# A change to a kernel

A Trainium2 kernel in raw Bass for eight cores. Each change is traced through the code before it is run; then its result is given, and at the end why.

## The inputs

From the reference program:

~~~python
kernel_name = 'mk_sandwich_d1_jaxref_2048_3e9a0f'
def setup_inputs(seed: int = 0):
    np.random.seed(seed)
    _w = jnp.asarray
    def _L0_attn_setup():
        import jax, jax.numpy as jnp
        import numpy as np
        B, T, D_MODEL = (4, 2048, 2048)
        NUM_HEADS, HEAD_SIZE = (16, 128)
        MODEL_SIZE = 2048
        key = jax.random.key(seed)
        ks = jax.random.split(key, 9)
        s = 0.02 / np.sqrt(D_MODEL)
        so = 0.02 / np.sqrt(NUM_HEADS * HEAD_SIZE)
        return {'query': jax.random.normal(ks[0], (B, T, D_MODEL), jnp.float32), 'w_q': jax.random.normal(ks[1], (D_MODEL, NUM_HEADS * HEAD_SIZE), jnp.float32) * s, 'b_q': jnp.zeros((NUM_HEADS * HEAD_SIZE,), jnp.float32), 'w_k': jax.random.normal(ks[2], (D_MODEL, NUM_HEADS * HEAD_SIZE), jnp.float32) * s, 'b_k': jnp.zeros((NUM_HEADS * HEAD_SIZE,), jnp.float32), 'w_v': jax.random.normal(ks[3], (D_MODEL, NUM_HEADS * HEAD_SIZE), jnp.float32) * s, 'b_v': jnp.zeros((NUM_HEADS * HEAD_SIZE,), jnp.float32), 'w_o': jax.random.normal(ks[4], (NUM_HEADS * HEAD_SIZE, MODEL_SIZE), jnp.float32) * so, 'b_o': jnp.zeros((MODEL_SIZE,), jnp.float32)}
    _L0_attn_in = _L0_attn_setup()
    def _L0_ffn_setup():
        import jax, jax.numpy as jnp
        import numpy as np
        ZERO_POINT = 128.0
        def _dequant(wq, scale):
            return (wq.astype(jnp.float32) - ZERO_POINT) * scale[:, None]
        key = jax.random.key(seed)
        ks = jax.random.split(key, 7)
        H, I = (2048, 8192)
        B, S = (2, 2048)
        hidden_state = jax.random.normal(ks[0], (B, S, H), dtype=jnp.float32)
        gate_w = jax.random.randint(ks[1], (I, H), 0, 256, dtype=jnp.int32)
        up_w = jax.random.randint(ks[2], (I, H), 0, 256, dtype=jnp.int32)
        down_w = jax.random.randint(ks[3], (H, I), 0, 256, dtype=jnp.int32)
        gate_scale = jax.random.uniform(ks[4], (I,), dtype=jnp.float32) * 0.02
        up_scale = jax.random.uniform(ks[5], (I,), dtype=jnp.float32) * 0.02
        down_scale = jax.random.uniform(ks[6], (H,), dtype=jnp.float32) * 0.02
        return {'hidden_state': hidden_state, 'gate_w': gate_w, 'gate_scale': gate_scale, 'up_w': up_w, 'up_scale': up_scale, 'down_w': down_w, 'down_scale': down_scale}
    _L0_ffn_in = _L0_ffn_setup()
    _d = {
        "L0_attn_query": _L0_attn_in["query"],
        "L0_attn_w_q": _L0_attn_in["w_q"],
        "L0_attn_b_q": _L0_attn_in["b_q"],
        "L0_attn_w_k": _L0_attn_in["w_k"],
        "L0_attn_b_k": _L0_attn_in["b_k"],
        "L0_attn_w_v": _L0_attn_in["w_v"],
        "L0_attn_b_v": _L0_attn_in["b_v"],
        "L0_attn_w_o": _L0_attn_in["w_o"],
        "L0_attn_b_o": _L0_attn_in["b_o"],
        "L0_ffn_gate_w": _L0_ffn_in["gate_w"],
        "L0_ffn_gate_scale": _L0_ffn_in["gate_scale"],
        "L0_ffn_up_w": _L0_ffn_in["up_w"],
        "L0_ffn_up_scale": _L0_ffn_in["up_scale"],
        "L0_ffn_down_w": _L0_ffn_in["down_w"],
        "L0_ffn_down_scale": _L0_ffn_in["down_scale"],
    }
    _x0 = _d["L0_attn_query"]
    _d["L0_attn_query"] = jax.random.normal(jax.random.fold_in(jax.random.key(seed), 1), (8, 4096, 2048), dtype=_x0.dtype)
    del _x0
    return _d
~~~

## The kernel

This version passes the check below. Parts that the changes do not touch are left out, as marked.

~~~python
import numpy as np
from contextlib import ExitStack
import concourse.bass as bass
import concourse.mybir as mybir
from concourse.bass_utils import run_bass_kernel_spmd
F32 = mybir.dt.float32
BF16 = mybir.dt.bfloat16
I32 = mybir.dt.int32
AF = mybir.ActivationFunctionType
ALU = mybir.AluOpType
AX = mybir.AxisListType
T = 4096
D = 2048
NH = 16
FF = 8192
NC = D // 128
NI = FF // 128
NG = T // 512
NT = T // 128
NS = NH * NG
EPS = 1e-5
QSCALE = float(1.0 / np.sqrt(128.0))
SHIFT = 35.0
NCONV = 384
NB = 8
LN_EXP = "natural_log_exp_and_others"
def units(s):
    return 2 * (s % NG) + 2 if 0 <= s < NS else 0
UBASE = [0]
for _s in range(NS):
    UBASE.append(UBASE[-1] + units(_s))
NU = UBASE[NS]
PACE = [(0, 2.3), (5, 3.32), (11, 4.35), (19, 5.35), (72, 10.3)]
PACE_END = [(0, 2.3), (5, 3.32), (11, 4.35), (19, 5.35), (28, 6.3), (40, 7.3), (54, 8.3),
            (72, 8.4)]
def begun(h, t):
    pace = PACE_END if h == NH - 1 else PACE
    for (t0, f0), (t1, f1) in zip(pace, pace[1:]):
        if t <= t1:
            return NG * h + f0 + (f1 - f0) * (t - t0) / (t1 - t0)
def filler_block(p):
    out = []
    if p == 0:
        for i in range(4):
            out += [("TR", i, 0), ("TR", i, 1)]
    kqv = [(k, p, dc) for k in "KQV" for dc in range(NC)] if p < NS else [("", p, 0)]
    for n, f in enumerate(kqv):
        if p >= 1:
            if n == 0:
                out.append(("RQ", p - 1))
            if n == 4 or p == NS:
                out.append(("SR", p - 1))
            if n == 6 or p == NS:
                out.append(("VT", p - 1))
            if n == 10 or p == NS:
                out.append(("MH", p - 1))
        if n == 20:
            out.append(("SK", p))
        if n == 28:
            out.append(("NK", p))
        if n == 32:
            out.append(("RK", p))
        if n == 36:
            out.append(("SQ", p))
        if n == 44:
            out.append(("NQ", p))
        if p < NS:
            out.append(f)
        if p < NG - 1 and n % 6 == 2:
            i = 4 * (p + 1) + n // 12
            out.append(("TR", i, n // 6 % 2))
    return out
def deal():
    line = []
    for p in range(NS + 1):
        blk = filler_block(p)
        line += [(p + 0.25 * k / len(blk) if p == NS else p + k / len(blk), f)
                 for k, f in enumerate(blk)]
    out = {-1: [[]]}
    early = set()
    due = []
    def put(sl, f):
        if f in early:
            return
        if f in due:
            due.remove(f)
        elif due and f[0] in ("VT", "L", "NQ", "NK", "TR"):
            early.add(due[0])
            sl.append(due.pop())
        sl.append(f)
        if f[0] in ("NK", "NQ"):
            due.append(("R" + f[0][1], f[1]))
# ... lines 93 to 96 left out
    cv = 0
    for s in range(NS):
        h, g = s // NG, s % NG
        n_slots = units(s)
        out[s] = []
        for n in range(n_slots):
            sl = []
            if n == 1 and s >= 1:
                put(sl, ("L", s - 1))
            goal = begun(h, g * g + g + n + 1)
            while at < len(line) and line[at][0] < goal:
                put(sl, line[at][1])
                at += 1
            if n == min(2, n_slots - 1) and s >= 1:
                sl.append(("OB", s - 1))
            u = UBASE[s] + n
            while cv < NCONV and u >= 46 and cv * 1092 < (u - 46) * NCONV:
                sl.append(("CV", cv))
                cv += 1
            out[s].append(sl)
    out[NS] = [[("L", NS - 1), ("OB", NS - 1)]]
    return out
SLOTS = deal()
STEPS = list(range(-1, NS + 1))
IN_ORDER = [f for s in STEPS for sl in SLOTS[s] for f in sl]
ITEM = {}
# ... lines 123 to 125 left out
MISC = {}
for _f in IN_ORDER:
    if _f[0] in ("VT", "L", "NQ", "NK", "TR"):
        MISC[_f] = len(MISC)
MISC_AT = {j: f for f, j in MISC.items()}
XBUF = [i % 3 if i < 27 else (i - 27) % 2 for i in range(NT)]
XUSE = [XBUF[:i].count(XBUF[i]) for i in range(NT)]
XPREV = [max([j for j in range(i) if XBUF[j] == XBUF[i]], default=None) for i in range(NT)]
def build():
    nc = bass.Bass("TRN2", target_bir_lowering=False)
    def dram(name, shape, dt, kind):
        return nc.dram_tensor(name, shape, dt, kind=kind).ap()
# ... lines 138 to 140 left out
    bq_h = dram("bq", [128, NH], F32, "ExternalInput")
    bk_h = dram("bk", [128, NH], F32, "ExternalInput")
    bv_h = dram("bv", [128, NH], F32, "ExternalInput")
# ... lines 144 to 147 left out
    gs_h = dram("gs", [128, NI], F32, "ExternalInput")
    us_h = dram("us", [128, NI], F32, "ExternalInput")
    ds_h = dram("ds", [D], F32, "ExternalInput")
# ... lines 151 to 157 left out
    def conv_ends(k):
        if k < 256:
            ic, r = k // 4, k % 4
            a, b = (wgi_h, wg_h) if r < 2 else (wui_h, wu_h)
            lo = 8 * (r % 2)
            return a[ic][:, lo:lo + 8, :], b[ic][:, lo:lo + 8, :], (8, 128)
        m = k - 256
        c, q, r = m // 32, (m // 2) % 16, m % 2
        return (wdi_h[c][q][:, 2 * r:2 * r + 2, :], wd_h[c][q][:, 2 * r:2 * r + 2, :],
                (2, 512))
    ctx = ExitStack()
    with ctx:
        E = ctx.enter_context
        base = [16512]
        def region(size):
            at = base[0]
            base[0] += size
            return at
        XT = region(131072)
        KV = region(20480)
        QB = region(3072)
        VB = region(2048)
        WB = region(16384)
        ST = region(12288)
        CV = region(4096)
        PB = region(6144)
        AC = region(4096)
        HL = region(2048)
        OR = region(2048)
        LR = region(2048)
        OB = region(2048)
        SQ = region(2048)
        def sb(name, free, dt, at):
            return nc.alloc_sbuf_tensor_at(name, [128] + list(free), dt, offset=at)
        def small(name, n, dt=F32):
            size = n * (2 if dt == BF16 else 4)
            return sb(name, [n], dt, region((size + 31) // 32 * 32))
# ... lines 195 to 208 left out
        ob = [sb(f"ob{i}", [512], BF16, OB + 1024 * i) for i in range(2)]
        sqq = sb("sqq", [512], BF16, SQ)
        sqk = sb("sqk", [512], BF16, SQ + 1024)
        xin = [sb(f"xin{i}", [D], F32, at) for i, at in
               enumerate((ST, ST + 8192, XT + 16384 * 7 + 8192))]
        xn_a = [sb(f"xn{i}", [D], BF16, XT + 16384 * 7 + 4096 * i) for i in range(2)]
        xn_b = sb("xnb", [D], BF16, KV + 8 * 1024)
        wo_t = sb("wo_t", [NH, D], BF16, XT)
        og = [sb(f"og{i}", [NH, 512], BF16, XT + 65536 + 16384 * i) for i in range(2)]
        bo_t = sb("bo_t", [D], F32, XT + 98304)
        xr = [sb(f"xr{i}", [D], F32, XT + 98304 + 8192 * (1 + i)) for i in range(2)]
        osb = [sb("osb0", [D], F32, XT + 98304 + 24576), sb("osb1", [D], F32, KV)]
        x1t = [sb(f"x1t{i}", [D], F32, KV + 8192 * (1 + i)) for i in range(2)]
# ... lines 222 to 227 left out
        ds_t = sb("ds_t", [D], F32, XT + 90112)
        wdp = [sb(f"wdp{i}", [4, 512], BF16, XT + 98304 + 4096 * i) for i in range(8)]
        dsb = [sb(f"dsb{i}", [D], F32, KV + 8192 * i) for i in range(4)]
        XB = [PB, KV + 32768]
# ... lines 232 to 235 left out
        FS = KV + 49152
        st4 = sb("st4", [4, 24], F32, FS)
        mv4 = sb("mv4", [4, 2], F32, FS + 512)
        lt4 = sb("lt4", [4], F32, FS + 544)
        rs4 = sb("rs4", [4], F32, FS + 576)
        nm4 = sb("nm4", [4], F32, FS + 608)
        ident = small("ident", 128, BF16)
        mask2 = small("mask2", 256, BF16)
        ones = small("ones", 128, BF16)
        ioi = sb("ioi", [128], I32, ST)
        ioj = sb("ioj", [128], I32, ST + 512)
        eps_t = small("eps_t", 1)
        zero_t = small("zero_t", 1)
        bq_t = small("bq_t", NH)
        bk_t = small("bk_t", NH)
        bv_t = small("bv_t", NH)
        gs_t = small("gs_t", NI)
        us_t = small("us_t", NI)
        st_t = small("st", 96)
        sc = small("sc", 25)
        def cell(n):
            return sc[:, n:n + 1]
# ... lines 258 to 263 left out
        ps_s = [E(nc.psum_tensor(f"ps_s{n}", [128, 1024], F32)) for n in range(2)]
        ps_o = E(nc.psum_tensor("ps_o", [128, 512], F32))
        ps_m = E(nc.psum_tensor("ps_m", [128, 512], F32))
        ps_r = [E(nc.psum_tensor(f"ps_r{n}", [128, 512], F32)) for n in range(2)]
# ... lines 268 to 272 left out
        def sem(name):
            return E(nc.semaphore(name))
        const = sem("const")
        io_rdy = sem("io_rdy")
        cst_ld = sem("cst_ld")
        pe_s, pe_pv, pe_it, pe_ms = sem("pe_s"), sem("pe_pv"), sem("pe_it"), sem("pe_ms")
        pe_w, pe_tr = sem("pe_w"), sem("pe_tr")
# ... lines 280 to 282 left out
        ac_rl, ac_rs, ac_xn, ac_cv = sem("ac_rl"), sem("ac_rs"), sem("ac_xn"), sem("ac_cv")
# ... lines 284 to 306 left out
        ds_ld = sem("ds_ld")
        xb_ld = [sem(f"xb_ld{n}") for n in range(2)]
        xs_ld = [sem(f"xs_ld{n}") for n in range(4)]
        out_st = [sem(f"out_st{n}") for n in range(4)]
        block = E(nc.Block())
        def xn_of(t):
            return xn_a[t % 2] if t < 28 else xn_b
        def wi_of(kind, p):
            return 3 * (p // NG) + "KQV".index(kind)
        def xs_slot(b, tt):
            if b < NB - 1:
                return 2 * (b % 2) + tt % 2
            return 2 * ((b + tt // 2) % 2) + tt % 2
        XS_USE = {}
# ... lines 321 to 324 left out
        def bset(k):
            return bank[0:4] if k % 2 == 0 else bank[4:8]
        @block.tensor
        def _(t):
            def score(u, s, n):
# ... lines 330 to 336 left out
                k0 = s - g
                def key(kt):
                    return kb[(k0 + kt // 4) % 10][:, kt % 4 * 128:kt % 4 * 128 + 128]
                if n < 2 * g:
# ... lines 341 to 365 left out
                def val(kt):
                    return vb[(k0 + kt // 4) % 10][:, kt % 4 * 128:kt % 4 * 128 + 128]
# ... lines 368 to 401 left out
            def filler(f):
                kind = f[0]
                if kind in "KQV":
                    _, p, dc = f
                    j = ITEM[f[:2]]
                    wi = wi_of(kind, p)
                    if dc == 0:
                        if j >= 2:
                            t.wait_ge(ac_ev, j - 1)
                        if p % NG == 0:
                            t.wait_ge(w_ld[wi % 4], 16 * (wi // 4 + 1))
                        if p < NG and kind == "K":
                            t.wait_ge(ac_tx, 4 * p + 4)
                            t.wait_ge(dv_ev, 4 * p + 4)
                    ins = t.matmul(ps_r[j % 2][:], lhsT=wb[wi % 4][:, dc, :],
                                   rhs=xT[p % NG][:, dc, :],
                                   start=(dc == 0), stop=(dc == NC - 1))
                    if dc == NC - 1:
                        ins.then_inc(pe_it, 1)
                elif kind == "TR":
                    _, i, half = f
                    t.wait_ge(ac_xn, i + 1)
                    misc_free(f)
                    for c in range(8):
                        lo = (8 * half + c) * 128
                        ins = t.transpose(ps_mb[:, 128 * c:128 * c + 128],
                                          xn_of(i)[:, lo:lo + 128], ident[:])
                    ins.then_inc(pe_ms, 1)
                elif kind == "VT":
                    q = f[1]
                    misc_free(f)
                    t.wait_ge(ac_ev, ITEM[("V", q)] + 1)
                    for c in range(4):
                        ins = t.transpose(ps_mb[:, 128 * c:128 * c + 128],
                                          vT[q % 2][:, 128 * c:128 * c + 128], ident[:])
                    ins.then_inc(pe_ms, 1)
                elif kind == "L":
                    misc_free(f)
                    t.wait_ge(dv_hl, f[1] + 1)
                    t.matmul(ps_m[:], lhsT=ones[:], rhs=hi_t[:], start=True, stop=False)
                    ins = t.matmul(ps_m[:], lhsT=ones[:], rhs=lo_t[:],
                                   start=False, stop=True)
                    ins.then_inc(pe_ms, 1)
                elif kind == "NK":
                    misc_free(f)
                    t.wait_ge(dv_sq, 2 * f[1] + 1)
                    ins = t.matmul(ps_m[:], lhsT=ones[:], rhs=sqk[:], start=True, stop=True)
                    ins.then_inc(pe_ms, 1)
                elif kind == "NQ":
                    misc_free(f)
                    t.wait_ge(dv_sq, 2 * f[1] + 2)
                    ins = t.matmul(ps_m[:], lhsT=ones[:], rhs=sqq[:], start=True, stop=True)
                    ins.then_inc(pe_ms, 1)
# ... lines 455 to 470 left out
            def o_tr(i):
                t.wait_ge(ac_x2, i + 1)
                for half in range(2):
                    r = 2 * i + half
                    if r >= 2:
                        t.wait_ge(ac_tr, r - 1)
                    for c in range(8):
                        lo = (8 * half + c) * 128
                        ins = t.transpose(ps_rb[half][:, 128 * c:128 * c + 128],
                                          xn2[i % 2][:, lo:lo + 128], ident[:])
                    ins.then_inc(pe_tr, 1)
# ... lines 482 to 498 left out
            for b in range(NB):
# ... lines 500 to 523 left out
                for c in range(4):
                    bk4 = bset(b + c + 1)
                    for icq in range(16):
                        di = (4 * b + c) * 16 + icq
                        t.wait_ge(wd_ld[di % 8], 16 * (di // 8 + 1))
                        for kk in range(4):
                            ic = 4 * icq + kk
                            if c == 0 and ic in (0, 62, 63):
                                t.wait_ge(dv_h, b * NI + max(ic + 1, 62))
                            for tt in range(4):
                                if ic == 0:
                                    if c == 1:
                                        t.wait_ge(dv_h, (b + 1) * NI)
                                    elif c >= 2:
                                        t.wait_ge(dv_d, 4 * (4 * b + c - 2) + tt + 1)
# ... lines 539 to 548 left out
        def _(a):
            def rstd(n, c, seen):
                a.wait_ge(dv_ag, seen)
                a.activation(out=rs_c[c], in_=mv[c][:, 1:2], func=AF.Ln, bias=eps_t[:],
                             scale=1.0).then_inc(ac_rl, 1)
                a.wait_ge(ac_rl, n)
                a.activation(out=rs_c[c], in_=rs_c[c], func=AF.Exp, bias=zero_t[:],
                             scale=-0.5).then_inc(ac_rs, 1)
            def ln_rstd(i):
                if i >= 2:
                    a.wait_ge(ac_xn, i - 1)
                rstd(i + 1, i % 2, i + 1)
            def ln_apply(i):
                a.wait_ge(dv_nm, i + 1)
                if 2 <= i < 28:
                    a.wait_ge(pe_ms, MISC[("TR", i - 2, 1)] + 1)
                elif i > 28:
                    a.wait_ge(pe_ms, MISC[("TR", i - 1, 1)] + 1)
                a.activation(out=xn_of(i)[:], in_=xin[XBUF[i]][:], func=AF.Identity,
                             bias=nm_c[i % 2], scale=rs_c[i % 2]).then_inc(ac_xn, 1)
            def exp(u, s, n):
                g = s % NG
                a.wait_ge(pe_s, u + 1)
                if u >= 3:
                    a.wait_ge(pe_pv, u - 2)
                    a.wait_ge(dv_l, u - 2)
                if n == 0:
                    a.wait_ge(dv_mh, s + 1)
                w = 256 if n == 2 * g + 1 else 1024
                a.activation(out=pb[u % 3][:, 0:w], in_=ps_s[u % 2][:, 0:w], func=AF.Exp,
                             bias=mh_c[s % 4], scale=1.0).then_inc(ac_exp, 1)
            def oraw_out(s):
                a.wait_ge(pe_pv, UBASE[s + 1])
                if s >= 1:
                    a.wait_ge(dv_ob, s)
                a.copy(out=oraw[:], in_=ps_o[:]).then_inc(ac_or, 1)
            def filler(f):
                kind = f[0]
                if kind == "TR":
                    _, i, half = f
                    if half == 0:
                        p, lo = i // 4, i % 4 * 128
                        a.wait_ge(pe_ms, MISC[f] + 1)
                        a.copy(out=xT[p][:, 0:8, lo:lo + 128],
                               in_=ps_mb.rearrange("p (c t) -> p c t", t=128)
                               ).then_inc(ac_tx, 1)
                    elif i + 1 < NT:
                        ln_rstd(i + 1)
                        ln_apply(i + 1)
                elif kind in "KQV":
                    if f[2] == NC - 1:
                        p = f[1]
                        h = p // NG
                        j = ITEM[f[:2]]
                        a.wait_ge(pe_it, j + 1)
                        src = ps_r[j % 2][:]
                        if kind == "Q":
                            if p >= 3:
                                a.wait_ge(dv_sq, 2 * (p - 3) + 2)
                            a.activation(out=qb[p % 3][:], in_=src, func=AF.Identity,
                                         bias=bq_t[:, h:h + 1], scale=QSCALE
# ... lines 610 to 618 left out
                elif kind == "VT":
                    q = f[1]
                    a.wait_ge(pe_ms, MISC[f] + 1)
                    a.copy(out=vb[q % 10][:], in_=ps_mb[:, 0:512]).then_inc(ac_vt, 1)
                elif kind == "SR":
# ... lines 624 to 630 left out
                elif kind == "L":
                    s = f[1]
                    a.wait_ge(pe_ms, MISC[f] + 1)
                    a.activation(out=lr[:], in_=ps_m[:], func=AF.Ln, bias=zero_t[:],
                                 scale=1.0).then_inc(ac_ln, 1)
# ... lines 636 to 641 left out
                    if k >= 2:
                        a.wait_ge(c_st[0], 16 * (k // 2))
                    a.activation(out=cvt[0][:], in_=stg[k % 3][:], func=AF.Copy,
                                 bias=-128.0, scale=1.0).then_inc(ac_cv, 1)
            a.preload_act_table_set(LN_EXP)
            a.wait_ge(const, 1)
            ln_rstd(0)
            ln_apply(0)
            for s in STEPS:
                for n, sl in enumerate(SLOTS[s]):
                    if 0 <= s < NS:
                        u = UBASE[s] + n
                        if n == 0 and s >= 1:
                            oraw_out(s - 1)
# ... lines 656 to 665 left out
            def o_norm(i):
                if i >= 1:
                    a.wait_ge(ac_on, i)
                rstd(NT + 2 * i + 1, 2, NT + 2 * i + 1)
                a.wait_ge(dv_nm, NT + 2 * i + 1)
                a.activation(out=osb[i % 2][:], in_=osb[i % 2][:], func=AF.Identity,
                             bias=nm_c[2], scale=rs_c[2]).then_inc(ac_on, 1)
            def x_norm(i):
                if i >= 1:
                    a.wait_ge(ac_x2, i)
                rstd(NT + 2 * i + 2, 3, NT + 2 * i + 2)
                a.wait_ge(dv_nm, NT + 2 * i + 2)
                if i >= 2:
                    a.wait_ge(pe_tr, 2 * i - 2)
                a.activation(out=xn2[i % 2][:], in_=x1t[i % 2][:], func=AF.Identity,
                             bias=nm_c[3], scale=rs_c[3]).then_inc(ac_x2, 1)
            def x_take(i):
                if i >= 2:
                    a.wait_ge(x2_st[i % 2], 16 * (i // 2))
                for half in range(2):
                    a.wait_ge(pe_tr, 2 * i + half + 1)
                    a.copy(out=x2t[i % 2][:, 1024 * half:1024 * half + 1024],
                           in_=ps_rb[half]).then_inc(ac_tr, 1)
# ... lines 689 to 693 left out
            def block_rstd(b):
                a.preload_act_table_set(LN_EXP)
                a.wait_ge(dv_a4, 4 * b + 4)
                if b >= 1:
                    a.wait_ge(ac_ap, 4 * b)
                a.activation(out=lt4[:], in_=mv4[:, :, 1], func=AF.Ln, bias=eps_t[:],
                             scale=1.0).then_inc(ac_rl, 1)
                a.wait_ge(ac_rl, 3 * NT + b + 1)
                a.activation(out=rs4[:], in_=lt4[:], func=AF.Exp, bias=zero_t[:],
                             scale=-0.5).then_inc(ac_r4, 1)
                a.preload_act_table(AF.Silu)
            def block_norm(b, tt):
                a.wait_ge(dv_n4, b + 1)
                a.activation(out=dsb[tt][:], in_=dsb[tt][:], func=AF.Identity,
                             bias=nm4[:, tt:tt + 1], scale=rs4[:, tt:tt + 1]
                             ).then_inc(ac_ap, 1)
# ... lines 710 to 731 left out
        def _(v):
            def ln_stats(i):
                v.wait_ge(x_ld[XBUF[i]], 16 * (XUSE[i] + 1))
                if i >= 2:
                    v.wait_ge(dv_nm, i - 1)
                for c in range(4):
                    ins = v.bn_stats(out=stats[i % 2][:, 6 * c:6 * c + 6],
                                     in_=xin[XBUF[i]][:, 512 * c:512 * c + 512])
                ins.then_inc(dv_st, 1)
                v.wait_ge(dv_st, i + 1)
                v.bn_aggr(out=mv[i % 2], in_=stats[i % 2]).then_inc(dv_ag, 1)
            def nmr(n, c):
                v.wait_ge(ac_rs, n)
                v.scalar_tensor_tensor(out=nm_c[c], in0=mv[c][:, 0:1], scalar=-1.0,
                                       in1=rs_c[c], op0=ALU.mult, op1=ALU.mult
                                       ).then_inc(dv_nm, 1)
            def row_sum(u, s, n):
# ... lines 749 to 777 left out
                else:
                    v.wait_ge(dv_mk, 2 * s + 2)
                    v.wait_ge(dv_l, u)
                    v.tensor_tensor(out=acc[:, 256:512], in0=acc[:, 256:512],
                                    in1=p[:, 0:256], op=ALU.add).then_inc(dv_l, 1)
            def row_fold(s):
                v.wait_ge(dv_l, UBASE[s + 1])
                v.tensor_tensor(out=acc[:, 0:512], in0=acc[:, 0:512],
                                in1=acc[:, 512:1024], op=ALU.add).then_inc(dv_t, 1)
                v.wait_ge(dv_t, 3 * s + 2)
                if s >= 1:
                    v.wait_ge(pe_ms, MISC[("L", s - 1)] + 1)
                v.tensor_copy(out=hi_t[:], in_=acc[:, 0:512]).then_inc(dv_t, 1)
                v.wait_ge(dv_t, 3 * s + 3)
                v.tensor_tensor(out=lo_t[:], in0=acc[:, 0:512], in1=hi_t[:],
                                op=ALU.subtract).then_inc(dv_hl, 1)
            def mask(u, s, n):
                p = pb[u % 3]
                v.wait_ge(ac_exp, u + 1)
                if n == 2 * (s % NG):
                    v.tensor_tensor(out=p[:, 512:768], in0=p[:, 512:768], in1=mask2[:],
                                    op=ALU.mult)
                v.tensor_tensor(out=p[:, 0:128], in0=p[:, 0:128], in1=mask2[:, 0:128],
                                op=ALU.mult).then_inc(dv_mk, 1)
            def bound(q):
                v.wait_ge(ac_sq, q + 1)
                v.tensor_scalar(out=mh_c[q % 4], in0=bb_c, scalar1=-1.01, scalar2=SHIFT,
                                op0=ALU.mult, op1=ALU.add).then_inc(dv_mh, 1)
            def o_out(s):
                v.wait_ge(ac_lr, s + 1)
                v.wait_ge(ac_or, s + 1)
                if s >= 2:
                    v.wait_ge(o_st[s % 2], 16 * (s // 2))
                v.tensor_tensor(out=ob[s % 2][:], in0=oraw[:], in1=lr[:], op=ALU.mult
                                ).then_inc(dv_ob, 1)
            def filler(f):
                kind = f[0]
                if kind == "TR":
                    _, i, half = f
                    if half == 0:
                        if i + 1 < NT:
                            ln_stats(i + 1)
                    else:
                        p, lo = i // 4, i % 4 * 128
                        v.wait_ge(pe_ms, MISC[f] + 1)
                        v.tensor_copy(out=xT[p][:, 8:16, lo:lo + 128],
                                      in_=ps_mb.rearrange("p (c t) -> p c t", t=128)
                                      ).then_inc(dv_ev, 1)
                        if i + 1 < NT:
                            nmr(i + 2, (i + 1) % 2)
                elif kind == "SK":
                    p = f[1]
                    v.wait_ge(ac_ev, ITEM[("K", p)] + 1)
                    if p >= 1:
                        v.wait_ge(pe_ms, MISC[("NK", p - 1)] + 1)
                    v.tensor_tensor(out=sqk[:], in0=kb[p % 10][:], in1=kb[p % 10][:],
                                    op=ALU.mult).then_inc(dv_sq, 1)
                elif kind == "SQ":
                    p = f[1]
                    v.wait_ge(ac_ev, ITEM[("Q", p)] + 1)
                    if p >= 1:
                        v.wait_ge(pe_ms, MISC[("NQ", p - 1)] + 1)
                    v.tensor_tensor(out=sqq[:], in0=qb[p % 3][:], in1=qb[p % 3][:],
                                    op=ALU.mult).then_inc(dv_sq, 1)
                elif kind == "RK":
                    p = f[1]
                    v.wait_ge(pe_ms, MISC[("NK", p)] + 1)
                    if p >= 1:
                        v.wait_ge(dv_pr, p)
# ... lines 847 to 854 left out
                elif kind == "RQ":
                    p = f[1]
                    v.wait_ge(pe_ms, MISC[("NQ", p)] + 1)
                    v.tensor_reduce(out=nq_c, in_=ps_m[:], axis=AX.X, op=ALU.max
                                    ).then_inc(dv_nq, 1)
# ... lines 860 to 877 left out
            v.memset(eps_t[:], EPS)
            v.memset(zero_t[:], 0.0)
            v.memset(ones[:], 1.0)
            v.wait_ge(io_rdy, 1)
            v.tensor_tensor(out=ident[:], in0=ioj[:], in1=ioi[:], op=ALU.is_equal)
            v.tensor_tensor(out=mask2[:, 0:128], in0=ioj[:], in1=ioi[:], op=ALU.is_ge)
            v.tensor_tensor(out=mask2[:, 128:256], in0=ioj[:], in1=ioi[:], op=ALU.is_ge)
            v.wait_ge(cst_ld, 80)
            v.tensor_scalar(out=bq_t[:], in0=bq_t[:], scalar1=QSCALE, scalar2=None,
                            op0=ALU.mult, op1=ALU.bypass).then_inc(const, 1)
            ln_stats(0)
            nmr(1, 0)
            for s in STEPS:
                for n, sl in enumerate(SLOTS[s]):
                    if 0 <= s < NS:
                        u = UBASE[s] + n
                        row_sum(u, s, n)
                        if n + 1 < units(s):
                            if n + 1 >= 2 * (s % NG):
                                mask(u + 1, s, n + 1)
                        else:
                            if s + 1 < NS and (s + 1) % NG == 0:
                                mask(u + 1, s + 1, 0)
                            row_fold(s)
                    for f in sl:
                        filler(f)
                if s == -1:
                    mask(0, 0, 0)
            def o_evac(i, n):
                w = 4 * i + n
                v.wait_ge(pe_w, w + 1)
                if n == 0 and i >= 1:
                    v.wait_ge(dv_ag, NT + 2 * i - 1)
# ... lines 911 to 923 left out
            def x1_add(i):
                v.wait_ge(ac_on, i + 1)
                v.wait_ge(xr_ld[i % 2], 16 * (i // 2 + 1))
                if i >= 2:
                    v.wait_ge(x1_st[i % 2], 16 * (i // 2))
                    v.wait_ge(ac_x2, i - 1)
                v.tensor_tensor(out=x1t[i % 2][:], in0=osb[i % 2][:], in1=xr[i % 2][:],
                                op=ALU.add).then_inc(dv_x1, 1)
            def x1_stats(i):
                v.wait_ge(dv_x1, i + 1)
                if i >= 1:
                    v.wait_ge(dv_nm, NT + 2 * i)
                for c in range(4):
                    ins = v.bn_stats(out=stats[3][:, 6 * c:6 * c + 6],
                                     in_=x1t[i % 2][:, 512 * c:512 * c + 512])
                ins.then_inc(dv_st, 1)
                v.wait_ge(dv_st, NT + 2 * i + 2)
                v.bn_aggr(out=mv[3], in_=stats[3]).then_inc(dv_ag, 1)
# ... lines 942 to 974 left out
            def block_nm(b):
                v.wait_ge(ac_r4, b + 1)
                v.scalar_tensor_tensor(out=nm4[:], in0=mv4[:, :, 0], scalar=-1.0,
                                       in1=rs4[:], op0=ALU.mult, op1=ALU.mult
                                       ).then_inc(dv_n4, 1)
            def block_add(b, tt):
                sl = xs_slot(b, tt)
                buf = xs[sl // 2][sl % 2]
                v.wait_ge(ac_ap, 4 * b + tt + 1)
                v.wait_ge(xs_ld[sl], 16 * XS_USE[(b, tt)])
                v.tensor_tensor(out=buf[:], in0=dsb[tt][:], in1=buf[:], op=ALU.add
                                ).then_inc(dv_xa, 1)
# ... lines 987 to 1011 left out
        def _(g):
            def w_load(wi):
                g.dma_start(out=wb[wi % 4][:], in_=w_h[wi % 3][wi // 3]
                            ).then_inc(w_ld[wi % 4], 16)
            def og_load(gi):
                s = NS - NG + gi
                if gi < 2:
                    g.wait_ge(pe_it, ITEM[("V", NS - 4 + gi)] + 1)
                g.wait_ge(o_st[s % 2], 16 * (s // 2 + 1))
                g.dma_start(out=og[gi % 2][:],
                            in_=o_h.rearrange("h p t -> p h t")[:, :, 512 * gi:512 * gi + 512]
                            ).then_inc(og_ld[gi % 2], 16)
            def dead_group(p):
                j = p - (NS - NG)
                if j != 4 and j != 5 and j != 7:
                    g.wait_ge(pe_it, ITEM[("V", p)] + 1)
                if j < 4:
                    g.dma_start(out=wo_t[:, 4 * j:4 * j + 4, :],
                                in_=wo_h.rearrange("h p n -> p h n")[:, 4 * j:4 * j + 4, :]
                                ).then_inc(wo_ld, 16)
                elif j == 6:
                    g.dma_start(out=bo_t[:], in_=bo_h.partition_broadcast(128)
                                ).then_inc(bo_ld, 16)
            g.iota(ioj[:], pattern=[[1, 128]], base=0, channel_multiplier=0)
            g.iota(ioi[:], pattern=[[0, 128]], base=0, channel_multiplier=1
                   ).then_inc(io_rdy, 1)
            for wi in range(4):
                if wi >= 1:
                    g.wait_ge(ac_xn, (0, 2, 4, 8)[wi])
                w_load(wi)
            for s in STEPS:
                for sl in SLOTS[s]:
                    for f in sl:
                        if f[0] in "KQV" and f[2] == NC - 1 and f[1] % NG == NG - 1:
                            wi = wi_of(f[0], f[1]) + 4
                            if wi < 3 * NH:
                                g.wait_ge(pe_it, ITEM[f[:2]] + 1)
                                w_load(wi)
                        if f[0] == "V" and f[2] == NC - 1 and f[1] >= NS - NG:
                            dead_group(f[1])
# ... lines 1052 to 1060 left out
            for gi in range(2, NG):
                g.wait_ge(pe_w, 16 * (gi - 1))
                og_load(gi)
            def xb_load(b):
                for n in range(2):
                    g.wait_ge(x2_st[n], 16 * (2 * b + 2))
                g.dma_start(out=xb[b % 2][:],
                            in_=x2_h[4 * b:4 * b + 4].rearrange("i p c t -> p i c t")
                            ).then_inc(xb_ld[b % 2], 16)
            def xs_load(b, tt):
                sl = xs_slot(b, tt)
                g.dma_start(out=xs[sl // 2][sl % 2][:], in_=x1_h[4 * b + tt]
                            ).then_inc(xs_ld[sl], 16)
            def out_store(b, tt):
                sl = xs_slot(b, tt)
                i = 4 * b + tt
                g.wait_ge(dv_xa, i + 1)
                g.dma_start(out=out_h[128 * i:128 * i + 128, :], in_=xs[sl // 2][sl % 2][:]
                            ).then_inc(out_st[sl], 16)
            def out_done(b, tt):
                g.wait_ge(out_st[xs_slot(b, tt)], 16 * XS_USE[(b, tt)])
            xb_load(0)
            for n in range(2):
                g.wait_ge(c_st[n], 16 * (NCONV // 2))
            for n in range(2):
                g.wait_ge(x2_st[n], 16 * (NT // 2))
            xb_load(1)
            for n in range(2):
                g.wait_ge(x1_st[n], 16 * (NT // 2))
            for b in range(NB):
                g.wait_ge(pe_u, (b + 1) * NI)
                xs_load(b, 0)
                xs_load(b, 1)
# ... lines 1094 to 1111 left out
                    for tt in range(4):
                        out_store(b, tt)
            for tt in range(4):
                out_done(NB - 1, tt)
        @block.sync
        def _(q):
            for dst, src in ((bq_t, bq_h), (bk_t, bk_h), (bv_t, bv_h), (gs_t, gs_h),
                             (us_t, us_h)):
                q.dma_start(out=dst[:], in_=src).then_inc(cst_ld, 16)
            q.wait_ge(const, 1)
            for i in range(NT):
                if XPREV[i] is not None:
                    q.wait_ge(ac_xn, XPREV[i] + 1)
                q.dma_start(out=xin[XBUF[i]][:], in_=x_h[128 * i:128 * i + 128, :]
                            ).then_inc(x_ld[XBUF[i]], 16)
            def converted(k):
                if k % 2 == 0:
                    q.wait_ge(ac_cv, k // 2 + 1)
                else:
                    q.wait_ge(dv_cv, k // 2 + 1)
            def c_load(k):
                src, dst, shape = conv_ends(k)
                q.dma_start(out=stg[k % 3][:].rearrange("p (a b) -> p a b", b=shape[1]),
                            in_=src).then_inc(c_ld[k % 3], 16)
            def c_store(k):
                src, dst, shape = conv_ends(k)
                q.dma_start(out=dst,
                            in_=cvt[k % 2][:].rearrange("p (a b) -> p a b", b=shape[1])
                            ).then_inc(c_st[k % 2], 16)
            q.wait_ge(ac_xn, NT)
            for k in range(3):
                c_load(k)
# ... lines 1144 to 1148 left out
            def xr_load(i):
                if i < 2:
                    q.wait_ge(pe_it, ITEM[("V", NS - 2 + i)] + 1)
                else:
                    q.wait_ge(dv_x1, i - 1)
                q.dma_start(out=xr[i % 2][:], in_=x_h[128 * i:128 * i + 128, :]
                            ).then_inc(xr_ld[i % 2], 16)
            def x1_store(i):
                q.wait_ge(dv_x1, i + 1)
                q.dma_start(out=x1_h[i], in_=x1t[i % 2][:]).then_inc(x1_st[i % 2], 16)
            def x2_store(i):
                q.wait_ge(ac_tr, 2 * i + 2)
                q.dma_start(out=x2_h[i].rearrange("p c t -> p (c t)"), in_=x2t[i % 2][:]
                            ).then_inc(x2_st[i % 2], 16)
            def wgu_load(gi):
                k, m = gi // 2, gi % 2
                if gi >= 6:
                    q.wait_ge(pe_g if m == 0 else pe_u, k - 2)
                q.dma_start(out=wgu[gi % 6][:], in_=(wg_h if m == 0 else wu_h)[k % NI]
                            ).then_inc(wgu_ld[gi % 6], 16)
            def wd_load(di):
                if di >= 8:
                    q.wait_ge(pe_d, di - 7)
                q.dma_start(out=wdp[di % 8][:], in_=wd_h[di // 16 % 4][di % 16]
                            ).then_inc(wd_ld[di % 8], 16)
            xr_load(0)
            xr_load(1)
            for i in range(NT):
                x1_store(i)
                if i + 2 < NT:
                    xr_load(i + 2)
                if i >= 2:
                    x2_store(i - 2)
                if i == 28:
                    for n in range(2):
                        q.wait_ge(c_st[n], 16 * (NCONV // 2))
                    q.wait_ge(pe_w, 112)
                    for gi in range(6):
                        wgu_load(gi)
            q.wait_ge(pe_w, 4 * NT)
            q.dma_start(out=ds_t[:], in_=ds_h.partition_broadcast(128)).then_inc(ds_ld, 16)
            wgu_load(6)
            wgu_load(7)
            x2_store(30)
            wgu_load(8)
            wgu_load(9)
            x2_store(31)
            for di in range(8):
                wd_load(di)
            for b in range(NB):
                for j in range(2 * NI):
                    gi = 2 * NI * b + j + 6
                    if 10 <= gi < 2 * NI * NB:
                        wgu_load(gi)
                for j in range(64):
                    di = 64 * b + j + 8
                    if di < 64 * NB:
                        wd_load(di)
    return nc
# ... lines 1208 to 1213 left out
    def f32(z):
        return np.asarray(z, dtype=np.float32)
    def heads(z):
        return np.ascontiguousarray(f32(z).reshape(NC, 128, NH, 128).transpose(2, 1, 0, 3))
    def cols(z, n):
        return np.ascontiguousarray(f32(z).reshape(n, 128).T)
    def gate(z):
        return np.ascontiguousarray(
            np.asarray(z).reshape(NI, 128, NC, 128).transpose(0, 3, 2, 1))
# ... lines 1223 to 1241 left out
def kernel(**inputs):
    in_maps = _prep_inputs(**inputs)
    nc = build()
    res = run_bass_kernel_spmd(nc, in_maps, core_ids=list(range(8)))
    return np.stack([np.asarray(r["out"]) for r in res.results], axis=0)
~~~

## The check

Each version is built for the chip and then run in the instruction-level simulator with its race detector on. The run must end, and the outputs must be finite and agree with the reference within bounds. A version can fail by a data race, a semaphore race, a deadlock, NaN or inf, wrong values, a read of memory that it has not written, or a refusal by the build. The simulator fills memory that was never written with NaN and refuses most reads of bytes that still belong to an earlier tile.

## Change 1, to the kernel above

~~~diff
--- before.py
+++ after.py
@@ -30,9 +30,9 @@
 for _s in range(NS):
     UBASE.append(UBASE[-1] + units(_s))
 NU = UBASE[NS]
-PACE = [(0, 2.3), (5, 3.32), (11, 4.35), (19, 5.35), (72, 10.3)]
-PACE_END = [(0, 2.3), (5, 3.32), (11, 4.35), (19, 5.35), (28, 6.3), (40, 7.3), (54, 8.3),
-            (72, 8.4)]
+PACE = [(0, 2.15), (2, 2.75), (5, 3.32), (11, 4.35), (19, 5.35), (72, 10.15)]
+PACE_END = [(0, 2.15), (2, 2.75), (5, 3.32), (11, 4.35), (19, 5.35), (28, 6.3), (40, 7.3),
+            (54, 8.3), (56, 8.31), (72, 8.9)]
 def begun(h, t):
     pace = PACE_END if h == NH - 1 else PACE
     for (t0, f0), (t1, f1) in zip(pace, pace[1:]):
@@ -50,19 +50,17 @@
                 out.append(("RQ", p - 1))
             if n == 4 or p == NS:
                 out.append(("SR", p - 1))
-            if n == 6 or p == NS:
+            if n == 8 or p == NS:
                 out.append(("VT", p - 1))
             if n == 10 or p == NS:
                 out.append(("MH", p - 1))
-        if n == 20:
+        if n == 17:
             out.append(("SK", p))
-        if n == 28:
+        if n == 30:
             out.append(("NK", p))
-        if n == 32:
-            out.append(("RK", p))
-        if n == 36:
-            out.append(("SQ", p))
-        if n == 44:
+        if n == 33:
+            out += [("RK", p), ("SQ", p)]
+        if n == 47:
             out.append(("NQ", p))
         if p < NS:
             out.append(f)
@@ -76,6 +74,17 @@
         blk = filler_block(p)
         line += [(p + 0.25 * k / len(blk) if p == NS else p + k / len(blk), f)
                  for k, f in enumerate(blk)]
+    for s in range(NS):
+        h, g = (s + 1) // NG, (s + 1) % NG
+        if s + 1 == NS:
+            break
+        lo = begun(h, g * g + g + (g > 0))
+        hi = begun(h, g * g + g + units(s + 1))
+        c = min(k + z for k in range(int(lo) - 1, int(lo) + 3) for z in (0.365, 0.76)
+                if k + z > lo)
+        assert c < hi
+        line += [(c, ("L", s)), (min(c + 0.25, hi - 0.001), ("OB", s))]
+    line.sort(key=lambda e: e[0])
     out = {-1: [[]]}
     early = set()
     due = []
@@ -101,16 +110,12 @@
         out[s] = []
         for n in range(n_slots):
             sl = []
-            if n == 1 and s >= 1:
-                put(sl, ("L", s - 1))
             goal = begun(h, g * g + g + n + 1)
             while at < len(line) and line[at][0] < goal:
                 put(sl, line[at][1])
                 at += 1
-            if n == min(2, n_slots - 1) and s >= 1:
-                sl.append(("OB", s - 1))
             u = UBASE[s] + n
-            while cv < NCONV and u >= 46 and cv * 1092 < (u - 46) * NCONV:
+            while cv < NCONV and u >= 46 and cv * 1040 < (u - 46) * NCONV:
                 sl.append(("CV", cv))
                 cv += 1
             out[s].append(sl)
@@ -212,7 +217,7 @@
         xin = [sb(f"xin{i}", [D], F32, at) for i, at in
                enumerate((ST, ST + 8192, XT + 16384 * 7 + 8192))]
         xn_a = [sb(f"xn{i}", [D], BF16, XT + 16384 * 7 + 4096 * i) for i in range(2)]
-        xn_b = sb("xnb", [D], BF16, KV + 8 * 1024)
+        xn_b = [sb("xnb0", [D], BF16, KV + 8 * 1024), sb("xnb1", [D], BF16, WB + 3 * 4096)]
         wo_t = sb("wo_t", [NH, D], BF16, XT)
         og = [sb(f"og{i}", [NH, 512], BF16, XT + 65536 + 16384 * i) for i in range(2)]
         bo_t = sb("bo_t", [D], F32, XT + 98304)
@@ -242,8 +247,8 @@
         ident = small("ident", 128, BF16)
         mask2 = small("mask2", 256, BF16)
         ones = small("ones", 128, BF16)
-        ioi = sb("ioi", [128], I32, ST)
-        ioj = sb("ioj", [128], I32, ST + 512)
+        ioi = sb("ioi", [128], I32, PB)
+        ioj = sb("ioj", [128], I32, PB + 512)
         eps_t = small("eps_t", 1)
         zero_t = small("zero_t", 1)
         bq_t = small("bq_t", NH)
@@ -310,7 +315,7 @@
         out_st = [sem(f"out_st{n}") for n in range(4)]
         block = E(nc.Block())
         def xn_of(t):
-            return xn_a[t % 2] if t < 28 else xn_b
+            return xn_a[t % 2] if t < 28 else xn_b[t % 2]
         def wi_of(kind, p):
             return 3 * (p // NG) + "KQV".index(kind)
         def xs_slot(b, tt):
@@ -560,10 +565,8 @@
                 rstd(i + 1, i % 2, i + 1)
             def ln_apply(i):
                 a.wait_ge(dv_nm, i + 1)
-                if 2 <= i < 28:
+                if i >= 2:
                     a.wait_ge(pe_ms, MISC[("TR", i - 2, 1)] + 1)
-                elif i > 28:
-                    a.wait_ge(pe_ms, MISC[("TR", i - 1, 1)] + 1)
                 a.activation(out=xn_of(i)[:], in_=xin[XBUF[i]][:], func=AF.Identity,
                              bias=nm_c[i % 2], scale=rs_c[i % 2]).then_inc(ac_xn, 1)
             def exp(u, s, n):
@@ -592,14 +595,16 @@
                         a.copy(out=xT[p][:, 0:8, lo:lo + 128],
                                in_=ps_mb.rearrange("p (c t) -> p c t", t=128)
                                ).then_inc(ac_tx, 1)
-                    elif i + 1 < NT:
-                        ln_rstd(i + 1)
-                        ln_apply(i + 1)
+                    elif i + 2 < NT:
+                        ln_rstd(i + 2)
+                        ln_apply(i + 2)
                 elif kind in "KQV":
                     if f[2] == NC - 1:
                         p = f[1]
                         h = p // NG
                         j = ITEM[f[:2]]
+                        if j == 0:
+                            a.wait_ge(const, 2)
                         a.wait_ge(pe_it, j + 1)
                         src = ps_r[j % 2][:]
                         if kind == "Q":
@@ -645,8 +650,9 @@
                                  bias=-128.0, scale=1.0).then_inc(ac_cv, 1)
             a.preload_act_table_set(LN_EXP)
             a.wait_ge(const, 1)
-            ln_rstd(0)
-            ln_apply(0)
+            for i in range(2):
+                ln_rstd(i)
+                ln_apply(i)
             for s in STEPS:
                 for n, sl in enumerate(SLOTS[s]):
                     if 0 <= s < NS:
@@ -815,16 +821,16 @@
                 if kind == "TR":
                     _, i, half = f
                     if half == 0:
-                        if i + 1 < NT:
-                            ln_stats(i + 1)
+                        if i + 2 < NT:
+                            ln_stats(i + 2)
                     else:
                         p, lo = i // 4, i % 4 * 128
                         v.wait_ge(pe_ms, MISC[f] + 1)
                         v.tensor_copy(out=xT[p][:, 8:16, lo:lo + 128],
                                       in_=ps_mb.rearrange("p (c t) -> p c t", t=128)
                                       ).then_inc(dv_ev, 1)
-                        if i + 1 < NT:
-                            nmr(i + 2, (i + 1) % 2)
+                        if i + 2 < NT:
+                            nmr(i + 3, i % 2)
                 elif kind == "SK":
                     p = f[1]
                     v.wait_ge(ac_ev, ITEM[("K", p)] + 1)
@@ -881,12 +887,15 @@
             v.wait_ge(io_rdy, 1)
             v.tensor_tensor(out=ident[:], in0=ioj[:], in1=ioi[:], op=ALU.is_equal)
             v.tensor_tensor(out=mask2[:, 0:128], in0=ioj[:], in1=ioi[:], op=ALU.is_ge)
-            v.tensor_tensor(out=mask2[:, 128:256], in0=ioj[:], in1=ioi[:], op=ALU.is_ge)
+            v.tensor_tensor(out=mask2[:, 128:256], in0=ioj[:], in1=ioi[:], op=ALU.is_ge
+                            ).then_inc(const, 1)
+            ln_stats(0)
+            ln_stats(1)
+            nmr(1, 0)
+            nmr(2, 1)
             v.wait_ge(cst_ld, 80)
             v.tensor_scalar(out=bq_t[:], in0=bq_t[:], scalar1=QSCALE, scalar2=None,
                             op0=ALU.mult, op1=ALU.bypass).then_inc(const, 1)
-            ln_stats(0)
-            nmr(1, 0)
             for s in STEPS:
                 for n, sl in enumerate(SLOTS[s]):
                     if 0 <= s < NS:
@@ -896,9 +905,9 @@
                             if n + 1 >= 2 * (s % NG):
                                 mask(u + 1, s, n + 1)
                         else:
+                            row_fold(s)
                             if s + 1 < NS and (s + 1) % NG == 0:
                                 mask(u + 1, s + 1, 0)
-                            row_fold(s)
                     for f in sl:
                         filler(f)
                 if s == -1:
@@ -1035,13 +1044,16 @@
             g.iota(ioj[:], pattern=[[1, 128]], base=0, channel_multiplier=0)
             g.iota(ioi[:], pattern=[[0, 128]], base=0, channel_multiplier=1
                    ).then_inc(io_rdy, 1)
-            for wi in range(4):
+            for wi in range(3):
                 if wi >= 1:
-                    g.wait_ge(ac_xn, (0, 2, 4, 8)[wi])
+                    g.wait_ge(ac_xn, 2 * wi)
                 w_load(wi)
             for s in STEPS:
                 for sl in SLOTS[s]:
                     for f in sl:
+                        if f == ("TR", NT - 1, 1):
+                            g.wait_ge(pe_ms, MISC[f] + 1)
+                            w_load(3)
                         if f[0] in "KQV" and f[2] == NC - 1 and f[1] % NG == NG - 1:
                             wi = wi_of(f[0], f[1]) + 4
                             if wi < 3 * NH:
@@ -1080,6 +1092,8 @@
             def out_done(b, tt):
                 g.wait_ge(out_st[xs_slot(b, tt)], 16 * XS_USE[(b, tt)])
             xb_load(0)
+            g.wait_ge(pe_w, 4 * NT)
+            g.dma_start(out=ds_t[:], in_=ds_h.partition_broadcast(128)).then_inc(ds_ld, 16)
             for n in range(2):
                 g.wait_ge(c_st[n], 16 * (NCONV // 2))
             for n in range(2):
@@ -1115,11 +1129,11 @@
                 out_done(NB - 1, tt)
         @block.sync
         def _(q):
-            for dst, src in ((bq_t, bq_h), (bk_t, bk_h), (bv_t, bv_h), (gs_t, gs_h),
-                             (us_t, us_h)):
-                q.dma_start(out=dst[:], in_=src).then_inc(cst_ld, 16)
-            q.wait_ge(const, 1)
             for i in range(NT):
+                if i == 2:
+                    for dst, src in ((bq_t, bq_h), (bk_t, bk_h), (bv_t, bv_h), (gs_t, gs_h),
+                                     (us_t, us_h)):
+                        q.dma_start(out=dst[:], in_=src).then_inc(cst_ld, 16)
                 if XPREV[i] is not None:
                     q.wait_ge(ac_xn, XPREV[i] + 1)
                 q.dma_start(out=xin[XBUF[i]][:], in_=x_h[128 * i:128 * i + 128, :]
@@ -1174,6 +1188,9 @@
             xr_load(0)
             xr_load(1)
             for i in range(NT):
+                if i == NT - 1:
+                    wgu_load(6)
+                    wgu_load(7)
                 x1_store(i)
                 if i + 2 < NT:
                     xr_load(i + 2)
@@ -1185,20 +1202,18 @@
                     q.wait_ge(pe_w, 112)
                     for gi in range(6):
                         wgu_load(gi)
-            q.wait_ge(pe_w, 4 * NT)
-            q.dma_start(out=ds_t[:], in_=ds_h.partition_broadcast(128)).then_inc(ds_ld, 16)
-            wgu_load(6)
-            wgu_load(7)
-            x2_store(30)
             wgu_load(8)
             wgu_load(9)
+            x2_store(30)
+            wgu_load(10)
+            wgu_load(11)
             x2_store(31)
             for di in range(8):
                 wd_load(di)
             for b in range(NB):
                 for j in range(2 * NI):
                     gi = 2 * NI * b + j + 6
-                    if 10 <= gi < 2 * NI * NB:
+                    if 12 <= gi < 2 * NI * NB:
                         wgu_load(gi)
                 for j in range(64):
                     di = 64 * b + j + 8
~~~

### Trace

1. Hunks in order.
   - `PACE`, `PACE_END`: new filler pacing.
   - `filler_block`: VT, SK, NK, RK, SQ, NQ move.
   - `deal`: L and OB enter `line` by key, then a sort; CV divisor 1040.
   - `xn_b` becomes two buffers, the second at `WB + 3 * 4096`; `ioi`/`ioj` move to PB.
   - Layer norm runs two tiles ahead on ACT and DVE.
   - `const` gets two increments; ACT waits for 2 at j == 0.
   - `row_fold` goes before the head-boundary mask.
   - GpSimd: `w_load(3)` comes after TR(31,1), and it takes over `ds_t`.
   - Sync: constant loads at i == 2, no `const` wait; `wgu_load` 6 to 11 come earlier.

2. Start-up. Sync loads xin[0] and xin[1] with no wait; they lie at ST and ST+8192. Are the iota tiles overwritten? They are now in PB, whose early writer is `exp` into `pb`. ACT first passes `const >= 1`, which rides on the last `mask2` op, after every read of `ioj`/`ioi`. Closed. PE reads `ident` only after `ac_xn`, which follows that wait.

3. `const`. DVE increments at mask2 (1) and at the bq scaling (2), the latter after `cst_ld` 80. Sync issues those five loads at i == 2, before `XPREV` matters, so nothing blocks them. ACT's first bias read is at j == 0, after `const >= 2`. Both increments come from DVE in order.

4. Two tiles ahead, first trips. DVE runs stats 0, stats 1, `nmr(1,0)`, `nmr(2,1)`. ACT runs rstd 0 (`dv_ag >= 1`), apply 0 (`dv_nm >= 1`), rstd 1, apply 1. `nmr(2,1)` needs `ac_rs` 2, which ACT gives after apply 0, whose `dv_nm` 1 comes earlier on DVE. No cycle.

5. Middle trip, tile 18. DVE runs stats at TR(16,0): `dv_nm >= 17`, supplied by tile 16's nmr at TR(14,1). ACT at TR(16,1) waits `ac_xn >= 17`, then `dv_ag >= 19`. `nmr(i + 3, i % 2)` is `nmr(19, 0)`, right for tile 18. Could it overwrite `nm_c[0]` while apply 16 reads it? It waits `ac_rs >= 19`, and rstd 18 follows `ac_xn >= 17`. Closed. Buffer xin[0] held tile 15; its reload waits `ac_xn >= 16`.

6. Last tiles. Tiles 28 and 30 use xnb0, 29 and 31 xnb1. Apply 28 at TR(26,1) waits TR(26,1); apply 30 waits TR(28,1), the previous reader of xnb0. xnb1 lies in the fourth 4096-byte piece of WB. Does a weight land there early? `range(3)` drops wi 3, and GpSimd issues it after `pe_ms` for TR(31,1), the last read of xnb1. TR(31,1) is in block 6 (n = 44); K of p = 8, the first user, waits `w_ld[3]`. `w_load(4)` is met in block 7, later. xT[7] overwrites xn_a and xin[2] from TR(28,0), and tile 27's transposes precede that on PE. Tile 29's xin load needs `ac_xn >= 28`, from apply 27 at TR(25,1), so no stall.

7. L placement against the waits. `row_fold(s)` waits for `L(s-1)` on PE and runs on DVE before the fillers of the last slot of s. Can L sit in that slot behind a consumer that DVE has yet to run?
   - g = 0: c = 2.365, goals 2.45 and 2.75: slot 0.
   - g = 1: c = 3.365, goals 2.94, 3.13, 3.32, 3.49: slot 3, the last.
   - g = 2: 3.76 in slot 1 (3.663 to 3.835).
   - g = 7: 9.365, after 8.79 and well below 10.15; in the last head 8.365 lies between 8.347 and 8.384.

   Only g = 1 is dangerous.

8. g = 1 by hand. For heads from 1 on, the block has 57 entries. VT is at 10/57 = 0.175, MH at 13/57 = 0.228, SK at 21/57 = 0.368, after L. Slot 3 begins at 0.32, so the ps_m predecessor is VT, which ACT copies out, an earlier slot. In head 0 the block has 65 entries: TR(17,0) is at 21/65 = 0.323, inside slot 3, but `ac_tx` from ACT empties it, and its input comes from apply 17, at TR(15,1). TR(16,1), which DVE copies out, is at 0.2, slot 2. SK is at 24/65 = 0.369, after L. So no pending DVE item stands before L. The body of `misc_free` is left out; the order above gives it nothing later on DVE to wait for. Closed.

9. OB. OB(s-1) has key min(c + 0.25, hi − 0.001): g = 1 gives 3.4907, above 3.365, inside step s. `oraw_out(s)` in the next step waits `dv_ob >= s`, and L(s), which rewrites `lr`, comes after it. The smallest gap to hi is 3.365 against 3.49, so the assert holds.

10. Pace. MH(s) has key about s + 1.23. One slot before each step the goals are 2.45 (g = 1), 3.32, 4.35, 5.35, 6.256, 7.34, 8.61; g = 5 is tightest, 6.256 against 6.231. Enough. K of 8h+10 ends near 10.3 and the head ends at 10.15, so `% 10` reuse does not come sooner. Last head: the end block stops by 128.25, L(126) at 128.365, limit 128.9. SQ stays after Q (n = 31), NQ after SQ, and `dv_sq` keeps order. CV 383 falls at u = 1084, below 1152; the first CV at u = 47 follows all TR items (goal at 47 is 7.89).

11. Row fold before mask. At a head boundary row_fold(s) needs L(s-1), slots earlier, and row sums already done. Nothing needs the mask for that. Closed.

12. `ds_t`. It covers XT+90112 to 98304, inside og[1]. GpSimd waits `pe_w >= 128`, the last read of og. One increment of `ds_ld` remains.

13. Sync tail. At i == 31 `wgu_load(6)` and `(7)` wait `pe_g >= 1` and `pe_u >= 1`, now ahead of x1_store(31) and x2_store(29). Does PE need those stores to reach the first gate? `x_take(31)` waits `x2_st[1] >= 240`, which includes tile 29, so it waits behind them. o_tr(31) needs only `ac_tr` 61 and 62, from `x_take(30)`, whose store of tile 28 is issued at i = 30. x1_add(31) needs the store of tile 29 and xr of 31, both issued at i = 29. So PE passes o_tr(31) without x_take(31). Whether the first gate then waits for `ac_tr` 64 is in left-out lines; nothing printed makes it do so. The later loads 8 to 11 need `pe_g`, `pe_u` 2 and 3, with x2_store(29) already issued. The loop resumes at 12, each load once.

14. The removed `pe_w` wait in sync. Loads 6 to 11 carry `pe_g`/`pe_u` waits for their slots; wd loads follow x2_store(31), `ac_tr >= 64`, which follows all use of bo_t, xr and osb0. Closed.

15. No printed line fails. The riskiest new access is xnb1 in the weight buffer, closed by GpSimd's `pe_ms` wait before `w_load(3)`. The riskiest wait is `wgu_load(6)` ahead of x2_store(29), with step 13's unseen lines as the remaining doubt. The forecast is a pass.

Verdict before the run: it passes the check (chance of passing: 77 in 100).

### Result

The version passed the check. It also gave the right result on a Trainium2 chip.

## Why change 1 passed

A near version deadlocked:

~~~text
DeadlockException: Deadlock detected!
simulate(): machine quiescent with 5 timeline(s) still parked — deadlock:
  Core 0: DVE waits for PL, PL waits for PE, PE waits for DVE.
  Core 0: DVE is stuck at I-57801 (EventSemaphore, just before kernel.py:817): o_st0 (Sem166) is 0 and must be >= 16. PL I-70042 (DMACopy, kernel.py:1066) would add 16, but comes 3 instructions after I-70039, where PL is stuck; 63 more instructions would add to it.
[cut]
~~~

From that version to this one:

~~~diff
--- before.py
+++ after.py
@@ -1045,8 +1045,6 @@
             g.iota(ioi[:], pattern=[[0, 128]], base=0, channel_multiplier=1
                    ).then_inc(io_rdy, 1)
-            for wi in range(4):
-                if wi == 3:
-                    g.wait_ge(pe_ms, MISC[("TR", NT - 1, 1)] + 1)
-                elif wi >= 1:
+            for wi in range(3):
+                if wi >= 1:
                     g.wait_ge(ac_xn, 2 * wi)
                 w_load(wi)
@@ -1054,4 +1052,7 @@
                 for sl in SLOTS[s]:
                     for f in sl:
+                        if f == ("TR", NT - 1, 1):
+                            g.wait_ge(pe_ms, MISC[f] + 1)
+                            w_load(3)
                         if f[0] in "KQV" and f[2] == NC - 1 and f[1] % NG == NG - 1:
                             wi = wi_of(f[0], f[1]) + 4
~~~

The easiest place to break was the load of `wb[3]`, whose bytes `xnb1` now borrows. It must follow the last read of `xnb1`, by `("TR", 31, 1)`. GpSimd issues its list in order, and this list also carries stores that DVE waits for.

The near version made that wait before the `for s in STEPS` loop. Its message has PL stuck at I-70039, three instructions before the DMACopy I-70042 that would raise `o_st0` from 0 to 16. DVE needs that 16, likely in `o_out(2)`: `v.wait_ge(o_st[s % 2], 16 * (s // 2))`. PL waits for PE, and PE for DVE; which PE instruction is stuck is not printed. The cycle is the message's; the lines come from the code.

Here `if f == ("TR", NT - 1, 1):` puts wait and `w_load(3)` at that filler's own place in the list. By the keys, OB(0) is at about 3.491, OB(2) at 5.01 and TR(31,1) at 6 + 60/65 = 6.92. So, as far as the message's I-70042 is the store after OB(0), that store is issued before GpSimd can block at the moved wait, and the cycle does not form. The first user of `wb[3]`, K of p = 8, comes later and waits on `w_ld[3]`.

The trace in hindsight. Step 6 decided the data side: `w_load(3)` follows the last read of `xnb1`, and the first user waits. It did not test the other side, whether GpSimd held at that wait delays stores that DVE needs; the near version's run shows this was the real risk.

Step 13 is false in one phrase: o_tr(31) "needs only `ac_tr` 61 and 62". It first waits `ac_x2` >= 32. The conclusion stands, since the step also traces x1_add(31). Step 10 has one number a slot off: by `goal = begun(h, g * g + g + n + 1)` the goal of the slot u = 47 is begun(0, 48), about 7.98, and 7.89 is the goal of the slot before it. Both lie above the 6.92 of TR(31,1), so that point stands too.

Steps 8 and 13 rested on left-out lines, the body of `misc_free` and the start of the feed-forward loop. The runs, simulator and chip, settle both doubts as to a hang.

To carry over. When a load moves later on an in-order GpSimd list because its buffer is lent out, check both that its wait follows the last borrower's read and that no store needed to reach that wait stands behind it in the same list.
